# A change to a kernel

A Trainium2 kernel in raw Bass. Each change is traced through the code before it is run; then its result is given, and at the end why.

## The inputs

From the reference program:

~~~python
kernel_name = 'mk_decoder_preln_d1_seqx_r4_0d55a5'
~~~

The reference program's inputs, by name, type and shape:

~~~text
x: float32 [4, 1024, 256]
ctx_1024: float32 [4, 64, 256]
L0_attn_log_A: float32 [256, 64]
L0_attn_B_param: float32 [256, 64]
L0_attn_C_param: float32 [256, 64]
L0_attn_D_param: float32 [256]
L0_attn_log_dt: float32 [256]
L0_attn_ln_gamma: float32 [256]
L0_attn_ln_beta: float32 [256]
L0_attn_W_out: float32 [256, 256]
L0_attn_b_out: float32 [256]
L0_xattn_W_out: float32 [256, 256]
L0_xattn_b_out: float32 [256]
L0_ffn_w1_w: float32 [1024, 256]
L0_ffn_w1_s: float32 [1024]
L0_ffn_w2_w: float32 [1024, 256]
L0_ffn_w2_s: float32 [1024]
L0_ffn_h1_w: float32 [1024, 1024]
L0_ffn_h1_s: float32 [1024]
L0_ffn_h2_w: float32 [1024, 1024]
L0_ffn_h2_s: float32 [1024]
L0_ffn_w3_w: float32 [256, 1024]
L0_ffn_w3_s: float32 [256]
~~~

## The kernel

This version passes the check below. Parts that the changes do not touch are left out, as marked.

~~~python
import math
import numpy as np
import concourse.bass as bass
from concourse import mybir
from contextlib import ExitStack
F32 = mybir.dt.float32
F32R = mybir.dt.float32r
I32 = mybir.dt.int32
ACT = mybir.ActivationFunctionType
ALU = mybir.AluOpType
AX = mybir.AxisListType
P = 128
BATCH, T, DM = 4, 1024, 256
N = 64
L = 64
CH = T // L
BC = BATCH * CH
TOK = BATCH * T
TILES = TOK // P
KEYS, HEADS, HD = 64, 16, 16
HID = 1024
BLK = 512
NBLK = TOK // BLK
TPB = BLK // P
EPS = 1e-5
DH = DM // P
HC = HID // P
OCT = 8
GRP = 16
NGRP = P // GRP
# ... lines 31 to 37 stand in the diff
    def sb(name, shape, where):
        size = -(-4 * math.prod(shape[1:]) // 32) * 32
        at, take[where] = take[where], take[where] + size
        return nc.alloc_sbuf_tensor_at(name, shape, F32, offset=at)
    def sem(name):
        return ctx.enter_context(nc.semaphore(name))
    tok = nc.alloc_sbuf_tensor_at("tok", [P, BC, P], F32, offset=t["zone_a"])
    tok5 = tok[:, :, :].rearrange("p (b c) i -> p i b c", b=BATCH)
    GG = nc.alloc_sbuf_tensor_at("GG", [P, P, L], F32, offset=t["zone_a"] + 4 * P * BC)
    GGf = GG[:, :, :].rearrange("p d m -> p (d m)")
    EE = nc.alloc_sbuf_tensor_at("EE", [P, P, N], F32, offset=t["zone_e"])
    xres = nc.alloc_sbuf_tensor_at("xres", [P, TILES, DM], F32, offset=t["zone_b"])
    ring = sb("ring", [P, 4096], "c")
# ... lines 51 to 57 stand in the diff
    dec = sb("dec", [P, P, CH], "d")
    pk = sb("pk", [P, 6, P], "d")
    nat3 = sb("nat3", [P, 3, DH, N], "d")
    al2 = sb("al2", [P, 2, N], "d")
    w2 = sb("w2", [P, 2, N], "d")
    gam = sb("gam", [P, P], "d")
    bet = sb("bet", [P, P], "d")
    a64 = sb("a64", [P, P], "d")
    esc = sb("esc", [P, 1], "d")
    sv = sb("sv", [P, TILES], "d")
    rn = sb("rn", [P, 2, TILES], "d")
    spread = sb("spread", [P, 2, BC], "d")
    rs, ng = spread[:, 0, :], spread[:, 1, :]
    svn = sb("svn", [P, TILES], "d")
    rsm = sb("rsm", [P, TILES], "d")
    rsn = sb("rsn", [P, TILES], "d")
    ngn = sb("ngn", [P, TILES], "d")
# ... lines 75 to 82 stand in the diff
    alT = pair[3][:, 0:P]
# ... lines 84 to 99 stand in the diff
        sem("m_" + n) for n in ("dec0", "dec_rdy", "h_zero", "h_ps", "h_scan", "w_ps", "y_ps", "y_out"))
    y_t, y_tev, pr_ps, x1a, x1_st, base, base_b = (
        sem("m_" + n) for n in ("y_t", "y_tev", "pr_ps", "x1a", "x1_st", "base", "base_b"))
    w_in, k_in, wo_in, w_d, h1_d, h2_d, p0_ps = (sem("m_" + n) for n in ("w_in", "k_in", "wo_in", "w_d", "h1_d", "h2_d", "p0_ps"))
    def y_bank(i):
        return pair[2 if i in (1, 3) else 0][:, :]
    def p_bank(i):
        return pair[3 if i == 0 else 2 if i in (5, 7) else 1]
    def tt_load(e, g):
        for h in range(2):
            e.dma_start(TT[g % 4][L * h:L * h + L, :],
                        bass.AP(t["kr_h"], (8 * h + g) * (GRP * L), [[1, L], [1, GRP * L]])).then_inc(T_in[g % 4], 16)
    def entries_load(e, g):
        for h in range(2):
            e.dma_start(EE[L * h:L * h + L, GRP * g:GRP * g + GRP, :].rearrange("p d n -> p (d n)"),
                        bass.AP(t["alS_h"], (8 * h + g) * (GRP * N), [[0, L], [1, GRP * N]])).then_inc(E_in[g], 16)
    def sync_mixer(e):
        e.dma_start(nat3[:, :, :, :], a["coef"]).then_inc(coef_in, 16)
        e.dma_start(dtc[:, 0:2], a["log_dt"]).then_inc(coef_in, 16)
        for g in range(NBLK):
            e.dma_start(xres[:, 4 * g:4 * g + 4, :], a["x"][:, 4 * g:4 * g + 4, :]).then_inc(xr_in[g], 16)
            if g == 1:
                for row, c in ((0, P), (N, 0)):
                    e.dma_start(edit[row:row + 1, 0, :], a["Dp"][c:c + P].rearrange("(o d) -> o d", o=1)).then_inc(d_in, 16)
        e.wait_ge(coef, 2)
        for u in range(2):
            e.dma_start(alS[P * (1 - u):P * (2 - u), :], al2[:, u, :]).then_inc(al_st, 16)
        for g in range(8):
            e.dma_start(tok[:, 8 * g:8 * g + 8, :], a["xs"][:, 8 * g:8 * g + 8, :]).then_inc(x_in[g], 16)
# ... lines 129 to 157 stand in the diff
        e.dma_start(t["dh1"], a["h1"]).then_inc(h1_d, 16)
        e.wait_ge(w_d, 48)
        for n in ("w1", "w2", "w3"):
            e.dma_start(t[n].bitcast(F32), t["d" + n]).then_inc(w_in, 16)
    def sync_hidden(e):
        e.wait_ge(h1_d, 16)
        e.dma_start(t["h1"].bitcast(F32), t["dh1"]).then_inc(w_in, 16)
        e.dma_start(t["dh2"], a["h2"]).then_inc(h2_d, 16)
    def x1_store(e, i):
        e.wait_ge(x1a, i)
        e.dma_start(x1d[i], xres[:, 4 * i:4 * i + 4, :].rearrange("p j d -> p (j d)")).then_inc(x1_st, 16)
    def mask(e, g):
        e.wait_ge(T_in[g % 4], 32 * (g // 4 + 1))
        for h in range(2):
            e.wait_ge(t_mask, 2 * g + h)
            v = TT[g % 4][L * h:L * h + L, :].rearrange("p (d t) -> p d t", d=GRP)
            e.affine_select(out=v, in_=v, compare_op=ALU.is_ge, fill=0.0, base=L - 1,
                            pattern=[[0, GRP], [-1, L]], channel_multiplier=-1).then_inc(t_mask, 1)
    def bias(e, tile):
        e.wait_ge(base, tile + 1)
        e.tensor_tensor(xres[:, tile, :], xres[:, tile, :], bo[:, :], ALU.add).then_inc(base_b, 1)
# ... lines 179 to 211 stand in the diff
        for g, until in ((4, 0), (5, 0), (6, 0), (7, 4), (None, TILES)):
            for tile in range(done, until):
                bias(e, tile)
            done = until
            if g is not None:
                e.wait_ge(base_b, done)
                mask(e, g)
                e.wait_ge(t_mask, 2 * g + 2)
    def scalar(e):
        e.wait_ge(coef_in, 32)
        e.activation(dtc[:, 2:4], dtc[:, 0:2], ACT.Exp).then_inc(exps, 1)
        e.activation(natA, natA, ACT.Exp).then_inc(exps, 1)
        e.wait_ge(coef_t, 1)
        e.activation(pk[:, 0, :], alT, ACT.Exp, scale=-1.0).then_inc(pk_done, 1)
        for k in range(1, 6):
            e.activation(pk[:, k, :], alT, ACT.Exp, scale=-float(2 ** k)).then_inc(pk_done, 1)
# ... lines 228 to 240 stand in the diff
        def entry_exp(g):
            e.wait_ge(E_in[g], 32)
            v = EE[:, GRP * g:GRP * g + GRP, :].rearrange("p d n -> p (d n)")
# ... lines 244 to 266 stand in the diff
    def y_evac(e, i):
        e.wait_ge(y_t, i + 1)
        if i >= 4:
            e.wait_ge(pr_ps, i - 3)
# ... lines 271 to 276 stand in the diff
        e.tensor_tensor(natB, natB, natC, ALU.mult).then_inc(coef, 1)
        e.wait_ge(coef, 3)
        for u, h in enumerate((1, 0)):
# ... lines 280 to 287 stand in the diff
            e.wait_ge(g_row, k + 1)
            e.tensor_tensor(GG[:, :, L - 2 * n:L - n], GG[:, :, L - n:L], pk[:, k, :].unsqueeze(2).to_broadcast([P, P, n]), ALU.mult).then_inc(g_row, 1)
        def stats(first, until):
            for j in range(first, until):
# ... lines 292 to 305 stand in the diff
            here = slice(SB * b, SB * b + SB)
            e.wait_ge(powd, b + 1)
            e.scalar_tensor_tensor(rn[:, 1, here], mvn[:, here, 0], -1.0, rn[:, 0, here], ALU.mult, ALU.mult).then_inc(shift, 1)
            e.wait_ge(shift, b + 1)
            for h in range(2):
                for u in range(2):
                    e.tensor_copy(spread[L * h:L * h + L, :, 2 * SB * b + u:2 * SB * (b + 1):2], rn[L * u:L * u + L, :, here]).then_inc(spr, 1)
        def norms(b):
            e.wait_ge(spr, 4 * b + 4)
            for c in range(2 * SB * b + ACT_SHARE, 2 * SB * (b + 1)):
                if c % 8 == 0 or c == 2 * SB * b + ACT_SHARE:
                    e.wait_ge(x_in[c // 8], 16)
                e.tensor_scalar(tok[:, c, :], tok[:, c, :], rs[:, c:c + 1], ng[:, c:c + 1], ALU.mult, ALU.add).then_inc(z_dve, 1)
        def part(b, q):
            return tok[:, 2 * SB * b:2 * SB * (b + 1), 32 * q:32 * q + 32]
        def gamma(n):
            b, q = PARTS[n]
            e.wait_ge(z_rdy, ACT_SHARE * (b + 1))
            e.wait_ge(z_dve, (2 * SB - ACT_SHARE) * (b + 1))
            e.tensor_tensor(part(b, q), part(b, q), gam[:, 32 * q:32 * q + 32].unsqueeze(1).to_broadcast([P, 2 * SB, 32]), ALU.mult).then_inc(z_h, 1)
        def beta(n):
            b, q = PARTS[n]
            e.wait_ge(z_h, n + 1)
# ... lines 329 to 365 stand in the diff
        e.wait_ge(dec_rdy, 1)
        gamma(3)
        for o in range(NOCT):
            decay = dec[:, OCT * o:OCT * o + OCT, :].rearrange("p d c -> p (d c)")
            e.wait_ge(h_ps, o + 1)
            if o >= 2:
                e.wait_ge(y_ps, o - 1)
            for b in range(BATCH):
                seq = slice(OCT * CH * b, OCT * CH * (b + 1))
                ins = e.tensor_tensor_scan(scan[:, o % 2, seq], decay, hps[o % 2][:, seq], 0.0, ALU.mult, ALU.add)
            ins.then_inc(h_scan, 1)
            if o % 2 == 0 and 3 + o // 2 < len(PARTS):
# ... lines 378 to 384 stand in the diff
    def x1_add(e, i):
        e.wait_ge(base_b, 4 * i + 4)
        e.wait_ge(pr_ps, i + 1)
# ... lines 388 to 407 stand in the diff
                rhs = tok5[L * h:L * h + L, i, :, 0:CH - 1]
                rows = slice(N * (1 - h), N * (2 - h))
                out = hps[o % 2][rows, :].rearrange("p (b d c) -> p d b c", b=BATCH, d=OCT)[:, c, :, 1:CH]
                ins = e.matmul(out, EE[L * h:L * h + L, i, :], rhs, start=True, stop=True)
            return ins
        def within(o, c):
            i = OCT * o + c
            for h in range(2):
                rows = slice(L * h, L * h + L)
                ins = e.matmul(yps[o % 4][rows, c * BC:(c + 1) * BC], TT[o // 2 % 4][rows, (i % GRP) * L:(i % GRP + 1) * L], tok[rows, :, i], start=(c == 0), stop=False)
            return ins
        def carried(o, c):
            i = OCT * o + c
            for h in range(2):
                rows, other = slice(L * h, L * h + L), slice(N * (1 - h), N * (2 - h))
                ins = e.matmul(yps[o % 4][rows, c * BC:(c + 1) * BC], GG[other, i, :], scan[other, o % 2, :].rearrange("p (b d c) -> p d b c", b=BATCH, d=OCT)[:, c], start=False, stop=(c == OCT - 1))
            return ins
        e.wait_ge(z_b, 3)
        e.wait_ge(h_zero, 2)
        e.wait_ge(e_rdy, 1)
        for c in range(OCT):
            ins = state(0, c)
        ins.then_inc(h_ps, 1)
        for o in range(NOCT + 1):
            if o < NOCT and o % 2 == 0:
                e.wait_ge(t_mask, o + 2)
            if o + 1 < NOCT and o % 2 == 1:
                e.wait_ge(e_rdy, o // 2 + 2)
            if o + 1 < NOCT and o % 4 == 3:
                e.wait_ge(z_b, (4, 6, 8)[o // 4])
# ... lines 438 to 444 stand in the diff
                if c < OCT and o + 1 < NOCT:
                    ins = state(o + 1, c)
                    if c == OCT - 1:
                        ins.then_inc(h_ps, 1)
                if c < OCT and o < NOCT:
                    ins = within(o, c)
                    if c == OCT - 1:
                        ins.then_inc(w_ps, 1)
                if c == LAG and o >= 1:
                    e.wait_ge(w_ps, o)
                if c >= LAG and o >= 1:
                    ins = carried(o - 1, c - LAG)
                    if c == OCT + LAG - 1:
                        ins.then_inc(y_ps, 1)
    def y_turn(e, i):
        if i < 2:
            e.wait_ge(y_out, NOCT)
        else:
            e.wait_ge(y_tev, (1, 2, 3, 5, 6, 7)[i - 2])
        bank = y_bank(i)
        for c in range(8):
            ins = e.transpose(bank[:, c * P:(c + 1) * P], tok[:, 8 * i + c, :], rev[:, :])
        ins.then_inc(y_t, 1)
    def y_project(e, i, tiles=range(TPB)):
# ... lines 469 to 473 left out
        for j in tiles:
            for h in range(DH):
                ins = e.matmul(p_bank(i)[:, j * DM:(j + 1) * DM], yT[i % 4][:, h * BLK + j * P:h * BLK + (j + 1) * P],
                               woT[:, h, :], start=(h == 0), stop=(h == DH - 1))
# ... lines 478 to 481 left out
    return {"sync_mixer": sync_mixer, "sync_core": sync_core, "sync_hidden": sync_hidden, "gpsimd_prep": gpsimd_prep, "gpsimd_core": gpsimd_core, "scalar": scalar,
            "vector": vector, "tensor": tensor, "x1_store": x1_store, "y_evac": y_evac, "x1_add": x1_add, "y_turn": y_turn, "y_project": y_project,
            "x1_st": x1_st, "x1a": x1a, "w_in": w_in, "k_in": k_in, "w_d": w_d, "h2_d": h2_d, "pr_ps": pr_ps, "p0_ps": p0_ps, "y_tev": y_tev,
            "base_b": base_b, "h_scan": h_scan, "y_out": y_out, "xres": xres, "temps": take["d"]}
def layer_program(nc, ctx, a, t):
    m = mixer_parts(nc, ctx, a, t)
    take = {"a": t["zone_a"], "c": t["zone_c"], "d": t["zone_d"], "s": t["zone_s"]}
    def sb(name, shape, where, dt=F32):
        size = -(-4 * math.prod(shape[1:]) // 32) * 32
        at, take[where] = take[where], take[where] + size
        return nc.alloc_sbuf_tensor_at(name, shape, dt, offset=at)
    def sem(name):
        return ctx.enter_context(nc.semaphore(name))
    h1 = [sb("h1hi", [P, HC, BLK], "a", F32R), sb("h1lo", [P, HC, BLK], "a", F32R)]
    h2 = [sb("h2hi", [P, HC, BLK], "a", F32R), sb("h2lo", [P, HC, BLK], "a", F32R)]
    zT = [sb("zThi", [P, DH * BLK], "c", F32R), sb("zTlo", [P, DH * BLK], "c", F32R)]
    vb = sb("vbuf", [P, 2, BLK], "c")
    sg = sb("sg", [P, 2, BLK], "c")
# ... lines 500 to 502 left out
    qa = sb("qa", [P, DH, BLK], "d")
    prob = sb("prob", [P, 2, BLK], "d")
    pT = sb("pT", [P, 4, BLK], "d")
    kblk = sb("kblk", [P, BLK], "d")
# ... lines 507 to 518 left out
    pair, ident, scl = t["pair"], t["ident"], t["scl"]
    x1d, x2d = t["x1d"], t["x2d"]
    w1T, w2T, w3T, h1T, h2T, xwoT = (t[n] for n in ("w1T", "w2T", "w3T", "h1T", "h2T", "xW"))
    keysT = t["keys"]
    t_ps = [pair[3][:, 512 * k:512 * (k + 1)] for k in range(2)]
    h_ps = [pair[k // 2][:, 512 * (k % 2):512 * (k % 2) + 512] for k in range(4)]
    sc1, sc2, sch, sc3 = scl[:, 0:8], scl[:, 8:16], (scl[:, 16:24], scl[:, 24:32]), scl[:, 32:34]
    lead_prob = [nc.alloc_sbuf_tensor_at(f"lead_prob{k}", [P, 2, BLK], F32, offset=t["zone_a"] + 4 * P * BC + 4096 * k) for k in range(2)]
    assert m["temps"] <= t["zone_d"] + 22528
    names = ("x1_tile", "x2_tile", "wo_half", "h2_in", "xbo_in", "mk", "k_rdy", "v_rdy2", "vb0",
             "stat2", "aggr2", "var_rdy", "rstd", "nat_rdy", "nat_t", "x1b", "sc_ps", "mx", "sub", "exped", "summed", "rcp", "p_rdy",
             "p_t", "t_ev", "av", "wo_ps", "x2a", "x2_rdy", "z_hi", "z_lo", "mm", "sg_rdy", "v_rdy", "hi", "lo", "o_ev", "o_t", "fin1", "fin", "fin_b",
             "x1_in", "v_in", "xr_in", "x2_st", "out_st", "out_st_b", "step_v2", "step_s2", "checked", "folded", "col_st", "row_in", "flagged", "warm", "step_g2")
    S = {n: sem("f_" + n) for n in names}
# ... lines 533 to 542 left out
    def _(e):
        m["sync_mixer"](e)
        def attn_loads(j):
# ... lines 546 to 551 left out
            seq = j // (T // BLK)
# ... lines 553 to 557 left out
        def res_load(i):
# ... lines 559 to 561 left out
            e.dma_start(xr[:, :], blk_rows(x2d, i)).then_inc(S["xr_in"], 16)
        def out_store(i):
            for k in range(2):
                e.wait_ge(S[("fin", "fin_b")[k]], i + 1)
                e.dma_start(blk_rows(a["out"], i)[:, k * BLK:(k + 1) * BLK], xr[:, k * BLK:(k + 1) * BLK]).then_inc(S[("out_st", "out_st_b")[k]], 16)
        attn_loads(0)
        e.dma_start(xbo[:, :], a["xb"].partition_broadcast(P)).then_inc(S["xbo_in"], 16)
# ... lines 569 to 598 left out
    def _(e):
# ... lines 600 to 614 left out
        def out_bias(j):
            e.wait_ge(S["nat_rdy"], 8 * j + 4)
            for m in range(TPB):
                v = x1t[:, m * DM:(m + 1) * DM]
                e.tensor_tensor(v, v, xbo[:, :], ALU.add).then_inc(S["x1b"], 1)
        def keys(j):
            e.wait_ge(S["sc_ps"], 4 * j)
            for h in range(DH):
                src = keysT[:, bass.ds(j % NBLK // (T // BLK) * (DH * KEYS) + h * KEYS, KEYS)].unsqueeze(1).to_broadcast([P, 4, KEYS])
# ... lines 624 to 633 left out
        def body(i, attn):
# ... lines 635 to 639 left out
            if attn:
                values_clear(i + 1)
                out_bias(i + 1)
                keys(i + 2)
# ... lines 644 to 647 left out
        e.wait_ge(m["k_in"], 48)
        keys(0)
# ... lines 650 to 652 left out
        keys(1)
# ... lines 654 to 658 left out
    def _(e):
# ... lines 660 to 663 left out
        def q_evac(j):
            e.wait_ge(S["nat_t"], 2 * j + 1)
            e.activation(qa[:, :, :].rearrange("p a t -> p (a t)"), pair[3][:, :], ACT.Copy).then_inc(S["t_ev"], 1)
        def exp(j, u, n):
# ... lines 668 to 670 left out
            e.activation(v, v, ACT.Exp, scale=HD ** -0.5).then_inc(S["exped"], 1)
        def turn_evac(j, u):
            e.wait_ge(S["p_t"], 4 * j + (u + 1))
            first = u % 2 * 2 * P
            if u % 2 == 0:
                e.wait_ge(S["av"], 2 * j + u // 2)
            e.activation(pT[:, :, first:first + 2 * P].rearrange("p r (b t) -> p b r t", b=2),
                         pair[3][:, :].rearrange("p (b r t) -> p b r t", b=2, r=4), ACT.Copy).then_inc(S["t_ev"], 1)
        def av_evac(j, h):
            e.wait_ge(S["av"], 2 * j + (h + 1))
            e.activation(qa[:, h, :], t_ps[h], ACT.Copy).then_inc(S["t_ev"], 1)
        def z_evac(j):
            e.wait_ge(S["nat_t"], 2 * j + 2)
            for k in range(DH):
                e.activation(zT[0][:, k * BLK:(k + 1) * BLK], t_ps[k], ACT.Copy).then_inc(S["z_hi"], 1)
        def gated(i, attn):
            for m in range(HC + 1):
                if attn and m == 5:
                    q_evac(i + 1)
                if m < HC:
                    e.wait_ge(S["mm"], 26 * i + (m + 1))
                    e.wait_ge(S["v_rdy"], 8 * i + max(m - 1, 0))
                    e.activation(sg[:, m % 2, :], pair[m % 2][:, 0:512], ACT.Silu, scale=sc1[:, m:m + 1]).then_inc(S["sg_rdy"], 1)
                if m > 0:
                    e.wait_ge(S["v_rdy"], 8 * i + m)
                    e.activation(h1[0][:, m - 1, :], vb[:, (m - 1) % 2, :], ACT.Copy).then_inc(S["hi"], 1)
        def hidden(i, s):
# ... lines 698 to 702 left out
            e.activation(vb[:, s % 2, :], h_ps[s % 4], ACT.Gelu, scale=sc)
            e.activation(dst[0][:, m, :], h_ps[s % 4], ACT.Gelu, scale=sc).then_inc(S["hi"], 1)
        def out_evac(i, m):
            e.wait_ge(S["mm"], 26 * i + (25 + m))
            e.activation(sg[:, m, :], h_ps[m], ACT.Copy, scale=sc3[:, m:m + 1]).then_inc(S["o_ev"], 1)
# ... lines 708 to 749 left out
        e.wait_ge(m["k_in"], 48)
# ... lines 751 to 755 left out
    def _(e):
# ... lines 757 to 759 left out
        def stats(n):
            for m in range(TPB):
                e.bn_stats(st[:, m, :], x1t[:, m * DM:(m + 1) * DM]).then_inc(S["stat2"], 1)
            e.wait_ge(S["stat2"], 4 * n + 4)
            e.wait_ge(S["nat_rdy"], 4 * n)
            e.sem_inc(S["step_v2"], 1)
            for m in range(TPB):
                e.bn_aggr(mv[:, m, :], st[:, m, :]).then_inc(S["aggr2"], 1)
            e.wait_ge(S["aggr2"], 4 * n + 4)
            e.tensor_scalar_add(ve, mv[:, :, 1], EPS).then_inc(S["var_rdy"], 1)
# ... lines 770 to 774 left out
        def tile_stats(n, k):
            e.bn_stats(st[:, k, :], x1t[:, k * DM:(k + 1) * DM]).then_inc(S["stat2"], 1)
        def lead_variance(n):
            e.wait_ge(S["nat_rdy"], 4 * n)
            for k in range(TPB):
                e.wait_ge(S["stat2"], 4 * n + k + 1)
                e.bn_aggr(mv[:, k, :], st[:, k, :]).then_inc(S["aggr2"], 1)
            e.wait_ge(S["aggr2"], 4 * n + 4)
            e.tensor_scalar_add(ve, mv[:, :, 1], EPS).then_inc(S["var_rdy"], 1)
        def lead_x1():
            e.wait_ge(m["base_b"], 4)
            for k in range(TPB):
# ... lines 787 to 790 left out
                e.tensor_tensor(x1t[:, k * DM:(k + 1) * DM], pair[3][:, k * DM:(k + 1) * DM], m["xres"][:, k, :], ALU.add).then_inc(S["x1_tile"], 1)
                if k > 0:
                    e.wait_ge(S["x1_tile"], k)
                    tile_stats(0, k - 1)
            e.wait_ge(S["x1_tile"], TPB)
            tile_stats(0, TPB - 1)
            lead_variance(0)
        def lead_residual():
            e.wait_ge(S["x1b"], 4)
            for k in range(TPB):
# ... lines 801 to 803 left out
                e.tensor_tensor(v, pair[0][:, k * DM:(k + 1) * DM], v, ALU.add).then_inc(S["x2_tile" if k < TPB - 1 else "x2_rdy"], 1)
                if k > 0:
                    e.wait_ge(S["x2_tile"], k)
                    tile_stats(1, k - 1)
            e.wait_ge(S["x2_rdy"], 1)
            tile_stats(1, TPB - 1)
# ... lines 810 to 812 left out
        s4 = pair[2][:, :].rearrange("p (b h k) -> p b h k", b=2, h=8)
# ... lines 814 to 826 left out
        def normalised(j, u):
            e.wait_ge(S["exped"], 4 * j + (u + 1))
            p4 = pairwise(unit(j, u)[:, :, :])
            e.tensor_reduce(red[:, 1, :, :], p4, AX.X, ALU.add).then_inc(S["summed"], 1)
# ... lines 831 to 834 left out
        def residual(j):
            e.wait_ge(S["wo_ps"], j)
            e.wait_ge(S["x1b"], 4 * j + 4)
            e.tensor_tensor(x1t[:, :], pair[3][:, :], x1t[:, :], ALU.add).then_inc(S["x2_rdy"], 1)
            e.wait_ge(S["x2_rdy"], j + 1)
        def z_lo(j):
            for k in range(DH):
                here = slice(k * BLK, (k + 1) * BLK)
                e.wait_ge(S["z_hi"], DH * j + (k + 1))
                e.tensor_tensor(zT[1][:, here], t_ps[k], zT[0][:, here], ALU.subtract).then_inc(S["z_lo"], 1)
# ... lines 845 to 847 left out
        def checked(i, k):
            if k < 2:
                row = t[("h1", "h2")[k]][:, bass.ds(i, 1), :].rearrange("p a o -> p (a o)").bitcast(I32)
                parts = [(row[:, h * DM:(h + 1) * DM], DM) for h in range(4)]
# ... lines 852 to 864 left out
        def body(i, attn):
            j = i + 1
            if attn:
                e.wait_ge(S["x1_in"], 16 * j)
                stats(2 * j)
            for m in range(HC):
                e.wait_ge(S["sg_rdy"], 8 * i + (m + 1))
                e.wait_ge(S["lo"], 24 * i + max(m - 1, 0))
                e.scalar_tensor_tensor(vb[:, m % 2, :], pair[m % 2][:, 512:1024], sc2[:, m:m + 1], sg[:, m % 2, :],
# ... lines 874 to 883 left out
            for s in range(2 * HC):
# ... lines 885 to 891 left out
                if attn and s == 13:
                    residual(j)
                    stats(2 * j + 1)
# ... lines 895 to 906 left out
            e.wait_ge(S["xr_in"], 16 * i + 16)
            for k in range(2):
                here = slice(k * BLK, (k + 1) * BLK)
                e.wait_ge(S["o_t"], 2 * i + (k + 1))
                e.tensor_tensor(xr[:, here], pair[2][:, here], xr[:, here], ALU.add).then_inc(S[("fin", "fin_b")[k]], 1)
# ... lines 912 to 940 left out
    def _(e):
        m["tensor"](e)
        def turn_nat(n):
            e.wait_ge(S["nat_rdy"], 4 * n + 4)
            for k in range(DH):
                for m in range(TPB):
                    ins = e.transpose(pair[3][:, k * BLK + m * P:k * BLK + (m + 1) * P], nat[:, m, k * P:(k + 1) * P], ident[:, :])
            ins.then_inc(S["nat_t"], 1)
        def lead_turn(n):
            for k in range(TPB):
                e.wait_ge(S["nat_rdy"], 4 * n + k + 1)
                for h in range(DH):
                    ins = e.transpose(pair[3][:, h * BLK + k * P:h * BLK + (k + 1) * P], nat[:, k, h * P:(h + 1) * P], ident[:, :])
# ... lines 954 to 960 left out
        def scores(j, u):
# ... lines 962 to 972 left out
            for b in range(2):
                tile = 2 * (u % 2) + b
                for g in range(2):
                    ins = e.matmul(pair[2][:, g * BLK + b * 256:g * BLK + (b + 1) * 256], qa[64 * g:64 * g + 64, h, tile * P:(tile + 1) * P],
                                   kblk[64 * g:64 * g + 64, h * 256:(h + 1) * 256], start=True, stop=True)
            ins.then_inc(S["sc_ps"], 1)
        def turn_p(j, u):
            e.wait_ge(S["p_rdy"], 4 * j + (u + 1))
            e.wait_ge(S["t_ev"], 7 * j + (1 + u + u // 2))
            for b in range(2):
                for r in range(4):
                    c = b * 256 + r % 2 * P
                    ins = e.transpose(pair[3][:, b * BLK + r * P:b * BLK + (r + 1) * P], unit(j, u)[:, r // 2, c:c + P], ident[:, :])
# ... lines 986 to 994 left out
        def project(j):
            e.wait_ge(S["t_ev"], 7 * j + 7)
            for m in range(TPB):
                for k in range(DH):
                    ins = e.matmul(pair[3][:, m * DM:(m + 1) * DM], qa[:, k, m * P:(m + 1) * P], xwoT[:, k, :], start=(k == 0), stop=(k == DH - 1))
            ins.then_inc(S["wo_ps"], 1)
        def lead_project(k):
# ... lines 1002 to 1006 left out
            for n in range(TPB):
                ins = e.matmul(pair[0][:, n * DM:(n + 1) * DM], qa[:, k, n * P:(n + 1) * P], xwoT[:, k, :], start=(k == 0 and n % 2 == 0), stop=(k == DH - 1 and n % 2 == 1))
                if k == DH - 1 and n % 2 == 1:
                    ins.then_inc(S["wo_half"], 1)
        def gated_first(i):
            e.wait_ge(S["z_hi"], DH * i + DH)
            e.wait_ge(S["o_ev"], 2 * i)
            for g, w in enumerate((w1T, w2T)):
                for part in range(2):
                    if g == 0 and part == 1:
                        e.wait_ge(S["z_lo"], DH * i + DH)
                    for k in range(DH):
                        ins = e.matmul(pair[0][:, 512 * g:512 * g + 512], w[:, k, 0:P], zT[part][:, k * BLK:(k + 1) * BLK],
                                       start=(k == 0 and part == 0), stop=(k == DH - 1 and part == 1))
            ins.then_inc(S["mm"], 1)
        def gated(i, m):
# ... lines 1023 to 1027 left out
            for g, w in enumerate((w1T, w2T)):
                for k in range(DH):
                    for part in range(2):
                        ins = e.matmul(pair[m % 2][:, 512 * g:512 * g + 512], w[:, k, m * P:(m + 1) * P], zT[part][:, k * BLK:(k + 1) * BLK],
# ... lines 1032 to 1055 left out
        def turn_out(i):
            for k in range(DH):
                e.wait_ge(S["o_ev"], 2 * i + (k + 1))
                for m in range(TPB):
                    ins = e.transpose(pair[2][:, m * DM + k * P:m * DM + (k + 1) * P], sg[:, k, m * P:(m + 1) * P], ident[:, :])
# ... lines 1061 to 1086 left out
        first, second = range(TPB // 2), range(TPB // 2, TPB)
        e.wait_ge(m["k_in"], 48)
# ... lines 1089 to 1097 left out
        y_project(e, 2, first)
# ... lines 1099 to 1107 left out
        y_project(e, 4, first)
# ... lines 1109 to 1116 left out
        y_project(e, 6, first)
# ... lines 1118 to 1120 left out
        y_project(e, 7, first)
# ... lines 1122 to 1127 left out
def exact_weights_program(nc, ctx, a, t):
    def sb(name, shape, dt=F32):
        return ctx.enter_context(nc.sbuf_tensor(name, shape, dt))
    def sem(name):
        return ctx.enter_context(nc.semaphore(name))
    turned = {n: t[n].bitcast(F32) for n in ("w1", "w2", "w3", "h1", "h2")}
    ha = sb("haX", [P, HC, BLK])
    hb = sb("hbX", [P, HC, BLK])
    zT = sb("zTX", [P, DH * BLK])
    xt = sb("xtX", [P, TPB * DM])
    nat = sb("natX", [P, TPB, DM])
    sg = sb("sgX", [P, 2, BLK])
# ... lines 1140 to 1143 left out
    pair, ident, scl = t["pair"], t["ident"], t["scl"]
    h_ps = [pair[k // 2][:, 512 * (k % 2):512 * (k % 2) + 512] for k in range(4)]
    sc1, sc2, sch, sc3 = scl[:, 0:8], scl[:, 8:16], (scl[:, 16:24], scl[:, 24:32]), scl[:, 32:34]
    x_in, half, stat, aggr, var_rdy, rstd, nat_rdy, nat_t, z_rdy = (sem("x" + n) for n in (
        "x_in", "half", "stat", "aggr", "var_rdy", "rstd", "nat_rdy", "nat_t", "z_rdy"))
    mm, sg_rdy, gate_rdy, act_rdy, o_ev, o_t, fin, out_st, step_v, step_t = (sem("x" + n) for n in (
# ... lines 1150 to 1156 left out
    def _(e):
# ... lines 1158 to 1165 left out
    def _(e):
# ... lines 1167 to 1173 left out
    def _(e):
        with e.If(needed(e)):
            with e.Fori(0, NBLK) as i:
                e.wait_ge(nat_t, i + 1)
                e.activation(zT[:, :], pair[3][:, :], ACT.Copy).then_inc(z_rdy, 1)
                for m in range(HC):
                    e.wait_ge(mm, 26 * i + (m + 1))
                    e.wait_ge(gate_rdy, 8 * i + max(m - 1, 0))
                    e.activation(sg[:, m % 2, :], pair[m % 2][:, 0:512], ACT.Silu, scale=sc1[:, m:m + 1]).then_inc(sg_rdy, 1)
                for s in range(2 * HC):
                    m = s % HC
                    e.wait_ge(mm, 26 * i + (HC + s + 1))
                    e.activation((hb if s < HC else ha)[:, m, :], h_ps[s % 4], ACT.Gelu, scale=sch[s // HC][:, m:m + 1]).then_inc(act_rdy, 1)
                for m in range(DH):
                    e.wait_ge(mm, 26 * i + (25 + m))
                    e.activation(sg[:, m, :], h_ps[m], ACT.Copy, scale=sc3[:, m:m + 1]).then_inc(o_ev, 1)
    @block.vector
    def _(e):
        with e.If(needed(e)):
            with e.Fori(0, NBLK) as i:
                e.wait_ge(x_in, 16 * i + 16)
                for m in range(TPB):
                    e.bn_stats(st[:, m, :], xt[:, m * DM:(m + 1) * DM]).then_inc(stat, 1)
                e.wait_ge(stat, 4 * i + 4)
                e.sem_inc(step_v, 1)
                for m in range(TPB):
                    e.bn_aggr(mv[:, m, :], st[:, m, :]).then_inc(aggr, 1)
                e.wait_ge(aggr, 4 * i + 4)
# ... lines 1202 to 1205 left out
                for m in range(HC):
                    e.wait_ge(sg_rdy, 8 * i + (m + 1))
                    e.scalar_tensor_tensor(ha[:, m, :], pair[m % 2][:, 512:1024], sc2[:, m:m + 1], sg[:, m % 2, :], ALU.mult, ALU.mult).then_inc(gate_rdy, 1)
                e.wait_ge(o_t, i + 1)
                e.tensor_tensor(xt[:, :], pair[1][:, :], xt[:, :], ALU.add).then_inc(fin, 1)
    @block.tensor
    def _(e):
        with e.If(needed(e)):
# ... lines 1214 to 1217 left out
            with e.Fori(0, NBLK) as i:
                e.wait_ge(nat_rdy, 4 * i + 4)
                for k in range(DH):
                    for m in range(TPB):
                        ins = e.transpose(pair[3][:, k * BLK + m * P:k * BLK + (m + 1) * P], nat[:, m, k * P:(k + 1) * P], ident[:, :])
                ins.then_inc(nat_t, 1)
                for m in range(HC):
# ... lines 1225 to 1231 left out
                    for g, n in enumerate(("w1", "w2")):
                        ins = product(turned[n], lambda k: zT[:, k * BLK:(k + 1) * BLK], m, DH, pair[m % 2][:, 512 * g:512 * g + 512])
# ... lines 1234 to 1247 left out
                for m in range(TPB):
                    for k in range(DH):
                        ins = e.transpose(pair[1][:, m * DM + k * P:m * DM + (k + 1) * P], sg[:, k, m * P:(m + 1) * P], ident[:, :])
                ins.then_inc(o_t, 1)
def decoder_layer(nc, a):
    with ExitStack() as ctx:
        t = {}
        t["ident"] = ctx.enter_context(nc.sbuf_tensor("ident", [P, P], F32))
        t["pair"] = [ctx.enter_context(nc.psum_tensor(f"pair{k}", [P, 1024], F32)) for k in range(4)]
        t["flag"] = ctx.enter_context(nc.sbuf_tensor("flag", [1, 1], I32))
        kr_h = nc.dram_tensor("kernel_rows", [1, DM * L + L], F32, kind="Internal")
        al_h = nc.dram_tensor("alpha_rows", [DM, N], F32, kind="Internal")
        t["kr_h"], t["kr"], t["alS_h"], t["alS"] = kr_h, kr_h.ap(), al_h, al_h.ap()
# ... lines 1261 to 1263 left out
        for n, shape in (("scl", [P, 4 * HC + DH]), ("xW", [P, DH, DM]), ("keys", [P, BATCH * DH * KEYS])):
            h = ctx.enter_context(nc.sbuf_tensor(n, shape, F32))
            t[n] = h[tuple(slice(None) for _ in shape)]
# ... lines 1267 to 1289 left out
def layouts(x, ctx_1024, L0_attn_log_A, L0_attn_B_param, L0_attn_C_param, L0_attn_D_param, L0_attn_log_dt, L0_attn_ln_gamma,
# ... lines 1291 to 1293 left out
    out["x"] = np.asarray(x).reshape(TILES, P, DM).transpose(1, 0, 2)
    out["xs"] = np.asarray(x).reshape(BC, L, DH, P).transpose(2, 1, 0, 3).reshape(P, BC, P)
    out["ctx"] = np.asarray(ctx_1024)
    out["keys"] = np.asarray(ctx_1024).reshape(BATCH, KEYS, DH, P).transpose(3, 0, 2, 1).reshape(P, BATCH * DH * KEYS)
    out["coef"] = np.stack([np.asarray(v).reshape(DH, P, N) for v in (L0_attn_log_A, L0_attn_B_param, L0_attn_C_param)]).transpose(2, 0, 1, 3)
    out["log_dt"] = columns(L0_attn_log_dt)
    out["Dp"], out["gamma"], out["beta"] = L0_attn_D_param, L0_attn_ln_gamma, L0_attn_ln_beta
    out["ab"], out["xb"] = L0_attn_b_out, L0_xattn_b_out
    out["aW"], out["xW"] = turned(L0_attn_W_out, DH), turned(L0_xattn_W_out, DH)
    out["w1"], out["w2"], out["w3"] = turned(L0_ffn_w1_w, DH), turned(L0_ffn_w2_w, DH), turned(L0_ffn_w3_w, HC)
    out["h1"], out["h2"] = turned(L0_ffn_h1_w, HC), turned(L0_ffn_h2_w, HC)
    out["scl"] = np.concatenate([columns(v) for v in (L0_ffn_w1_s, L0_ffn_w2_s, L0_ffn_h1_s, L0_ffn_h2_s, L0_ffn_w3_s)], axis=1)
# ... lines 1306 to 1319 left out
~~~

## The check

Each version is built for the chip and then run in the instruction-level simulator with its race detector on. The run must end, and the outputs must be finite and agree with the reference within bounds. A version can fail by a data race, a semaphore race, a deadlock, NaN or inf, wrong values, a read of memory that it has not written, or a refusal by the build. The simulator fills memory that was never written with NaN and refuses most reads of bytes that still belong to an earlier tile.

## Change 1, to the kernel above

~~~diff
--- before.py
+++ after.py
@@ -31,7 +31,8 @@
 NOCT = P // OCT
 SB = 16
 LAG = 2
-ACT_SHARE = 20
+ACT_SHARE = 18
+ACT_STATS = (4, 16)
 PARTS = ((0, 0), (0, 1), (1, 0), (1, 1), (0, 2), (1, 2), (0, 3), (1, 3))
 def mixer_parts(nc, ctx, a, t):
     take = {"c": t["zone_c"], "d": t["zone_d"], "s": t["zone_s"]}
@@ -51,7 +52,7 @@
     woT = sb("woT", [P, DH, DM], "c")
     bo = sb("bo", [P, DM], "c")
     rev = sb("rev", [P, P], "c")
-    ones = sb("ones", [P, 32], "c")
+    pick = sb("pick", [P, 35], "c")
     stn = sb("stn", [P, TILES, 6], "d")
     mvn = sb("mvn", [P, TILES, 2], "d")
     scan = nc.alloc_sbuf_tensor_at("scan", [P, 2, BLK], F32, offset=t["x1t_at"])
@@ -75,8 +76,9 @@
     mhalf = sb("mhalf", [P, TILES], "d")
     edit = sb("edit", [P, 2, P], "d")
     dtc = sb("dtc", [P, 4], "d")
+    tsum = sb("tsum", [P, 2, SB], "d")
     TT = [ring[:, 1024 * k:1024 * (k + 1)] for k in range(4)]
-    ksb = ring[:, :].rearrange("p (a m) -> p a m", a=8)
+    ksb = ring[:, 0:1024].rearrange("p (a m) -> p a m", a=2)
     yT = [ring[:, 1024 * k:1024 * (k + 1)] for k in range(4)]
     natA, natB, natC = nat3[:, 0], nat3[:, 1], nat3[:, 2]
     pair = t["pair"]
@@ -84,16 +86,18 @@
     wT = pair[3][:, 512:512 + P]
     hps = [pair[1][:, 512 * k:512 * (k + 1)] for k in range(2)]
     yps = [pair[k][:, 512 * h:512 * (h + 1)] for k in (2, 0) for h in range(2)]
-    kps = [[pair[k][:, 512 * h:512 * (h + 1)] for h in range(2)] for k in (2, 0)]
+    kps = [pair[2][:, 512 * h:512 * (h + 1)] for h in range(2)]
+    junk = [pair[0][:, DM * k:DM * (k + 1)] for k in range(4)]
     ident = t["ident"]
     kr, alS, x1d = t["kr"], t["alS"], t["x1d"]
     coef_in, bc_in, d_in = (sem("m_" + n) for n in ("coef_in", "bc_in", "d_in"))
     x_in, E_in, xr_in = ([sem(f"m_{n}{g}") for g in range(8)] for n in ("x_in", "E_in", "xr_in"))
-    const, exps, coef, al_st, coef_t, pk_done, g_row, d_add = (
-        sem("m_" + n) for n in ("const", "exps", "coef", "al_st", "coef_t", "pk_done", "g_row", "d_add"))
+    const, exps, coef, al_st, coef_t, pk_done, g_row, d_add, w_row, g_back = (
+        sem("m_" + n) for n in ("const", "exps", "coef", "al_st", "coef_t", "pk_done", "g_row", "d_add", "w_row", "g_back"))
     k_ps, k_ev, kr_pad, e_rdy, t_mask = (sem("m_" + n) for n in ("k_ps", "k_ev", "kr_pad", "e_rdy", "t_mask"))
     kr_st = sem("m_kr_st")
     T_in = [sem(f"m_T_in{k}") for k in range(4)]
+    t_sum, t_mean, t_var = (sem("m_" + n) for n in ("t_sum", "t_mean", "t_var"))
     stat, aggr, sv_rdy, powd, shift, spr, z_rdy, z_dve, z_h, z_b, natural, nat_v = (
         sem("m_" + n) for n in ("stat", "aggr", "sv_rdy", "powd", "shift", "spr", "z_rdy", "z_dve", "z_h", "z_b", "natural", "nat_v"))
     dec0, dec_rdy, h_zero, h_ps, h_scan, w_ps, y_ps, y_out = (
@@ -129,29 +133,28 @@
         for v, dst in ((a["gamma"], gam), (a["beta"], bet)):
             for h in range(2):
                 e.dma_start(dst[L * h:L * h + L, :], v[P * h:P * h + P].partition_broadcast(L)).then_inc(bc_in, 16)
+        for h in range(2):
+            e.wait_ge(k_ev, h + 1)
+            for r in range(4):
+                c = (1 - h) * (P * L) + 2048 * r
+                e.dma_start(kr[0, c:c + 2048].rearrange("(q m) -> q m", q=4), ksb[r:P:32, h, :]).then_inc(kr_st, 16)
         e.wait_ge(al_st, 32)
-        for g in range(2):
-            entries_load(e, g)
-        e.dma_start(bo[:, :], a["ab"].partition_broadcast(P)).then_inc(wo_in, 16)
-        e.dma_start(woT[:, :, :], a["aW"]).then_inc(wo_in, 16)
-        for v in range(4):
-            for h in range(2):
-                u = 2 * v + h
-                e.wait_ge(k_ev, u + 1)
-                c = (1 - h) * (P * L) + v * 2048
-                e.dma_start(kr[0, c:c + 2048].rearrange("(q m) -> q m", q=4), ksb[0:P:32, u, :]).then_inc(kr_st, 16)
-        for n in ("xW", "keys", "scl"):
-            e.dma_start(t[n], a[n]).then_inc(k_in, 16)
+        entries_load(e, 0)
         e.wait_ge(kr_st, 128)
         e.wait_ge(kr_pad, 16)
         for g in range(4):
             tt_load(e, g)
-        for g in range(2, NGRP):
-            entries_load(e, g)
+            if g > 0:
+                entries_load(e, g)
+        e.dma_start(bo[:, :], a["ab"].partition_broadcast(P)).then_inc(wo_in, 16)
+        e.dma_start(woT[:, :, :], a["aW"]).then_inc(wo_in, 16)
+        for n in ("xW", "keys", "scl"):
+            e.dma_start(t[n], a[n]).then_inc(k_in, 16)
     def sync_core(e):
         for g in range(4, NGRP):
             e.wait_ge(w_ps, 2 * (g - 4) + 2)
             tt_load(e, g)
+            entries_load(e, g)
         e.wait_ge(h_ps, NOCT)
         for n in ("w1", "w2", "w3"):
             e.dma_start(t["d" + n], a[n]).then_inc(w_d, 16)
@@ -179,33 +182,47 @@
     def gpsimd_prep(e):
         e.memset(ident[:, :], 0.0).then_inc(const, 1)
         e.memset(rev[:, :], 0.0).then_inc(const, 1)
-        e.memset(ones[:, :], 1.0).then_inc(const, 1)
+        e.memset(pick[:, :], 0.0).then_inc(const, 1)
         e.memset(mhalf[:, :], -0.5).then_inc(const, 1)
         for h in range(2):
             e.wait_ge(const, 4 + h)
             e.iota(esc[L * h:L * h + L, :], [[0, 1]], base=-L, channel_multiplier=1, allow_small_or_imprecise_dtypes=True).then_inc(const, 1)
         e.wait_ge(const, 6)
+        e.memset(pick[:, 3:4], 1.0).then_inc(const, 1)
+        e.wait_ge(const, 7)
         e.affine_select(out=ident[:, :], in_=ident[:, :], compare_op=ALU.not_equal, fill=1.0, base=0,
                         pattern=[[-1, P]], channel_multiplier=1).then_inc(const, 1)
         for h in range(2):
             blk = rev[64 * h:64 * h + 64, 64 * h:64 * h + 64]
-            e.wait_ge(const, 7 + h)
+            e.wait_ge(const, 8 + h)
             e.affine_select(out=blk, in_=blk, compare_op=ALU.not_equal, fill=1.0, base=-63,
                             pattern=[[1, 64]], channel_multiplier=1).then_inc(const, 1)
-        e.wait_ge(const, 9)
+        e.wait_ge(const, 10)
         e.dma_start(kr[:, DM * L:DM * L + L], rev[0:1, L:2 * L]).then_inc(kr_pad, 16)
-        for b in range(2):
+        def power(b):
             here = slice(SB * b, SB * b + SB)
             e.wait_ge(sv_rdy, b + 1)
             e.tensor_tensor(rn[:, 0, here], sv[:, here], mhalf[:, 0:SB], ALU.pow).then_inc(powd, 1)
-        mask(e, 0)
-        e.wait_ge(t_mask, 2)
+        e.wait_ge(d_in, 32)
+        e.wait_ge(g_row, 7)
+        e.wait_ge(w_row, 2)
+        for row in (0, N):
+            v = GG[row:row + 1, :, L - 1]
+            e.tensor_tensor(v, v, edit[row:row + 1, 0, :], ALU.add).then_inc(d_add, 1)
+        e.wait_ge(d_add, 2)
+        power(0)
+        e.wait_ge(k_ps, 1)
+        e.wait_ge(powd, 1)
+        for row in (0, N):
+            e.tensor_copy(GG[row:row + 1, :, L - 1], edit[row:row + 1, 1, :]).then_inc(g_back, 1)
+        e.wait_ge(g_back, 2)
+        power(1)
+        for g in range(4):
+            mask(e, g)
+        e.wait_ge(t_mask, 8)
         e.wait_ge(nat_v, 1)
         e.tensor_tensor(rsm[:, :], svn[:, :], mhalf[:, :], ALU.pow).then_inc(natural, 1)
         e.wait_ge(natural, 1)
-        for g in range(1, 4):
-            mask(e, g)
-        e.wait_ge(t_mask, 8)
     def gpsimd_core(e):
         e.wait_ge(wo_in, 32)
         done = 0
@@ -228,13 +245,31 @@
         e.activation(a64[:, :], alT, ACT.Exp, scale=-float(L)).then_inc(pk_done, 1)
         e.wait_ge(pk_done, 7)
         e.activation(dec[:, :, 1:CH], a64[:, :].unsqueeze(2).to_broadcast([P, P, CH - 1]), ACT.Copy).then_inc(dec_rdy, 1)
-        def row_evac(v):
-            e.wait_ge(k_ps, v + 1)
+        e.wait_ge(g_row, 1)
+        for row in (0, N):
+            e.activation(edit[row:row + 1, 1, :], GG[row:row + 1, :, L - 1], ACT.Copy).then_inc(w_row, 1)
+        def tile_stats(first, until):
+            here, n = slice(first, until), until - ACT_STATS[0]
+            e.wait_ge(xr_in[first // 4], 16)
+            if n > 4:
+                e.wait_ge(t_var, n - 4)
+            for j in range(first, until):
+                e.activation(junk[j % 4], xres[:, j, :], ACT.Copy, accum_out=tsum[:, 0, j:j + 1]).then_inc(t_sum, 1)
+            e.wait_ge(t_sum, n)
+            e.activation(tsum[:, 1, here], tsum[:, 0, here], ACT.Copy, scale=-1.0 / (16 * DM)).then_inc(t_mean, 1)
+            e.activation(mvn[:, here, 0], tsum[:, 0, here], ACT.Copy, scale=1.0 / DM).then_inc(t_mean, 1)
+            e.wait_ge(t_mean, n // 2)
+            for j in range(first, until):
+                e.activation(junk[j % 4], xres[:, j, :], ACT.Square, bias=tsum[:, 1, j:j + 1], scale=1.0 / 16, accum_out=mvn[:, j, 1:2]).then_inc(t_var, 1)
+        def row_evac():
+            e.wait_ge(k_ps, 1)
             for h in range(2):
-                e.activation(ksb[:, 2 * v + h, :], kps[v % 2][h], ACT.Copy).then_inc(k_ev, 1)
+                e.activation(ksb[:, h, :], kps[h], ACT.Copy).then_inc(k_ev, 1)
         def norm_apply(b):
             e.wait_ge(spr, 4 * b + 4)
             for c in range(2 * SB * b, 2 * SB * b + ACT_SHARE):
+                if c == 6:
+                    row_evac()
                 if c % 8 == 0:
                     e.wait_ge(x_in[c // 8], 16)
                 e.activation(tok[:, c, :], tok[:, c, :], ACT.Identity, bias=ng[:, c:c + 1], scale=rs[:, c:c + 1]).then_inc(z_rdy, 1)
@@ -244,23 +279,22 @@
             e.activation(v, v, ACT.Exp, scale=esc[:, :]).then_inc(e_rdy, 1)
         def residual_base(j):
             e.activation(xres[:, j, :], xres[:, j, :], ACT.Identity, bias=ngn[:, j:j + 1], scale=rsn[:, j:j + 1]).then_inc(base, 1)
-        for v in range(4):
-            row_evac(v)
-        e.wait_ge(const, 9)
+        for first in range(*ACT_STATS, 4):
+            tile_stats(first, first + 4)
+        e.wait_ge(const, 10)
         norm_apply(0)
-        entry_exp(0)
         norm_apply(1)
-        for g in range(1, 3):
+        for g in range(3):
             entry_exp(g)
         done = 0
         for o in range(NOCT):
             e.wait_ge(y_ps, o + 1)
             e.activation(tok[:, :, OCT * o:OCT * o + OCT], yps[o % 4].rearrange("p (i c) -> p c i", i=OCT), ACT.Copy).then_inc(y_out, 1)
-            if o % 2 == 0 and 3 + o // 2 < NGRP:
+            if o % 2 == 1 and 3 + o // 2 < NGRP:
                 entry_exp(3 + o // 2)
-            if o == 2:
+            if o == 5:
                 e.wait_ge(natural, 3)
-            until = 0 if o < 2 else min(2 * o - 2 + max(0, o - 8), TILES)
+            until = 0 if o < 5 else min(3 * (o - 4), TILES)
             for j in range(done, until):
                 residual_base(j)
             done = until
@@ -271,6 +305,9 @@
         e.activation(yT[i % 4].rearrange("p (h c t) -> p c h t", h=DH, c=8),
                      y_bank(i).rearrange("p (c h t) -> p c h t", c=8, h=DH), ACT.Copy).then_inc(y_tev, 1)
     def vector(e):
+        for k in range(2):
+            e.memset(hps[k], 0.0).then_inc(h_zero, 1)
+        e.memset(dec[:, :, 0], 0.0).then_inc(dec0, 1)
         e.wait_ge(exps, 2)
         for u, h in enumerate((1, 0)):
             e.tensor_scalar(al2[:, u, :], natA[:, h, :], dtc[:, 2 + h:3 + h], None, ALU.mult).then_inc(coef, 1)
@@ -280,8 +317,6 @@
             e.tensor_scalar(w2[:, u, :], natB[:, h, :], dtc[:, 2 + h:3 + h], None, ALU.mult).then_inc(coef, 1)
         e.wait_ge(coef_t, 1)
         e.tensor_copy(GG[:, :, L - 1:L], wT.unsqueeze(2)).then_inc(g_row, 1)
-        for row in (0, N):
-            e.tensor_copy(edit[row:row + 1, 1, :], wT[row:row + 1, :]).then_inc(d_add, 1)
         def double(k):
             n = 2 ** k
             e.wait_ge(pk_done, k + 1)
@@ -292,14 +327,20 @@
                 if j % 4 == 0:
                     e.wait_ge(xr_in[j // 4], 16)
                 e.bn_stats(stn[:, j, :], xres[:, j, :]).then_inc(stat, 1)
+                n = j if j < SB else j - (ACT_STATS[1] - ACT_STATS[0])
                 if j % SB >= 2:
-                    e.wait_ge(stat, j - 1)
+                    e.wait_ge(stat, n - 1)
                     e.bn_aggr(mvn[:, j - 2, :], stn[:, j - 2, :]).then_inc(aggr, 1)
+        def last_two(b):
+            until, n = (ACT_STATS[0], TILES)[b], ACT_STATS[0] + SB * b
+            for j in (until - 2, until - 1):
+                e.wait_ge(stat, n - (until - 1 - j))
+                e.bn_aggr(mvn[:, j, :], stn[:, j, :]).then_inc(aggr, 1)
         def variances(b):
-            for j in (SB * b + SB - 2, SB * b + SB - 1):
-                e.wait_ge(stat, j + 1)
-                e.bn_aggr(mvn[:, j, :], stn[:, j, :]).then_inc(aggr, 1)
-            e.wait_ge(aggr, SB * b + SB)
+            n = ACT_STATS[0] + SB * b
+            if b == 0:
+                e.wait_ge(t_var, ACT_STATS[1] - ACT_STATS[0])
+            e.wait_ge(aggr, n)
             here = slice(SB * b, SB * b + SB)
             e.tensor_scalar(sv[:, here], mvn[:, here, 1], 1.0 + EPS, EPS * EPS, ALU.mult, ALU.add).then_inc(sv_rdy, 1)
         def spreads(b):
@@ -329,37 +370,26 @@
             e.tensor_tensor(part(b, q), part(b, q), bet[:, 32 * q:32 * q + 32].unsqueeze(1).to_broadcast([P, 2 * SB, 32]), ALU.add).then_inc(z_b, 1)
         for k in range(4):
             double(k)
-        stats(0, 4)
-        double(4)
-        stats(4, 8)
-        double(5)
-        e.wait_ge(d_in, 32)
-        e.wait_ge(d_add, 2)
-        e.wait_ge(g_row, 7)
-        for row in (0, N):
-            v = GG[row:row + 1, :, L - 1]
-            e.tensor_tensor(v, v, edit[row:row + 1, 0, :], ALU.add).then_inc(d_add, 1)
-        stats(8, 16)
+        stats(0, ACT_STATS[0])
+        last_two(0)
+        for k in range(4, 6):
+            double(k)
+        stats(SB, SB + 4)
         variances(0)
-        stats(16, 26)
+        stats(SB + 4, SB + 12)
         spreads(0)
-        stats(26, 32)
+        stats(SB + 12, TILES)
+        last_two(1)
         variances(1)
         e.tensor_scalar(svn[:, :], mvn[:, :, 1], EPS, None, ALU.add).then_inc(nat_v, 1)
-        for k in range(2):
-            e.memset(hps[k], 0.0).then_inc(h_zero, 1)
         norms(0)
         spreads(1)
-        e.wait_ge(k_ps, 4)
-        for row in (0, N):
-            e.tensor_copy(GG[row:row + 1, :, L - 1], edit[row:row + 1, 1, :]).then_inc(g_row, 1)
-        e.memset(dec[:, :, 0], 0.0).then_inc(dec0, 1)
         e.wait_ge(bc_in, 64)
         gamma(0)
-        norms(1)
         beta(0)
         gamma(1)
         beta(1)
+        norms(1)
         gamma(2)
         beta(2)
         e.wait_ge(dec0, 1)
@@ -378,7 +408,7 @@
                 beta(3 + o // 2)
             elif o % 2 == 1 and 4 + o // 2 < len(PARTS):
                 gamma(4 + o // 2)
-            if o == 1:
+            if o == 4:
                 e.wait_ge(natural, 1)
                 e.tensor_scalar(rsn[:, :], rsm[:, :], 1.0, None, ALU.add).then_inc(natural, 1)
                 e.scalar_tensor_tensor(ngn[:, :], mvn[:, :, 0], -1.0, rsm[:, :], ALU.mult, ALU.mult).then_inc(natural, 1)
@@ -388,20 +418,23 @@
         v = xres[:, 4 * i:4 * i + 4, :].rearrange("p j d -> p (j d)")
         e.tensor_tensor(v, p_bank(i)[:, :], v, ALU.add).then_inc(x1a, 1)
     def tensor(e):
-        e.wait_ge(const, 9)
+        e.wait_ge(const, 10)
         e.wait_ge(coef, 5)
         e.transpose(alT, al2[:, :, :].rearrange("p u n -> p (u n)"), ident[:, :])
         e.transpose(wT, w2[:, :, :].rearrange("p u n -> p (u n)"), ident[:, :]).then_inc(coef_t, 1)
         e.wait_ge(g_row, 7)
-        e.wait_ge(d_add, 4)
+        e.wait_ge(d_add, 2)
         for v in range(4):
-            if v >= 2:
-                e.wait_ge(k_ev, 2 * v - 2)
             for q in range(4):
                 for h in range(2):
                     c = (v * 32 + q * 8) * L
-                    ins = e.matmul(kps[v % 2][h][32 * q:32 * q + 32, :], ones[N * h:N * h + N, 0:32], GGf[N * h:N * h + N, c:c + 8 * L], start=True, stop=True)
-            ins.then_inc(k_ps, 1)
+                    ins = e.matmul(kps[h][32 * q:32 * q + 32, :], pick[N * h:N * h + N, 3 - v:35 - v], GGf[N * h:N * h + N, c:c + 8 * L], start=(v == 0), stop=(v == 3))
+        ins.then_inc(k_ps, 1)
+        e.wait_ge(pk_done, 7)
+        e.wait_ge(w_row, 2)
+        e.wait_ge(z_b, 2)
+        for _ in range(3):
+            e.matmul(pair[3][:, 0:BLK], ident[:, :], GGf[:, 0:BLK], start=True, stop=True)
         def state(o, c):
             i = OCT * o + c
             for h in range(2):
@@ -438,7 +471,7 @@
             if o >= 1:
                 e.wait_ge(h_scan, o)
             if o == 1:
-                e.wait_ge(g_row, 9)
+                e.wait_ge(g_back, 2)
             if 4 <= o < NOCT:
                 e.wait_ge(y_out, o - 3)
             for c in range(OCT + LAG):
~~~

### Trace

1. The hunks, in order.
- `ACT_SHARE` goes 20→18; `ACT_STATS = (4, 16)` is new.
- `ones` becomes `pick` [P,35] in zone c; `tsum` is added to zone d.
- `ksb` shrinks to ring columns 0:1024. `kps` is the two banks of pair[2]; `junk` is four quarters of pair[0].
- New semaphores are `w_row`, `g_back`, `t_sum`, `t_mean` and `t_var`.
- Sync queue: kernel-row stores come first, and entry and weight loads move later.
- GpSimd: the `const` count grows to 10, and it takes over the D edit, its undo and the mask order.
- ScalarE: `w_row` copies, `tile_stats`, one `row_evac` inside `norm_apply(0)`, later entry exps and residual base.
- VectorE: early memsets, fewer stats, reordered norms.
- TensorE: accumulating kernel-row matmuls, three spare matmuls, a `g_back` wait.

2. Space. Zone d sums to 768+256 (stn, mvn), 8192 (dec), 3072 (pk), 1536 (nat3), 5×512 (al2, w2, gam, bet, a64), 32, 128, 256, 512, 4×128, 128, 1024, 32 and 128 (tsum), which is 19136. The assert allows 22528. Zone c grows from 20096 to 20128 bytes; its limit is in lines left out.

3. `pick` and `const`. Four memsets give 4 and two iotas give 6. The memset of `pick[:, 3:4]` waits 6 and gives 7, ident waits 7 and gives 8, and the rev blocks wait 8 and 9 and give 10. TensorE and ScalarE wait 10, so every byte of `pick` is written before use.

4. Kernel-row matmuls. Window `pick[.., 3-v:35-v]` has its one at local column v: v=0 uses 3:35 and column 0, v=3 uses 0:32 and column 3. Output row 32q+v thus receives the sum for c=(32v+8q)L, and the other rows receive zero. Could the `start` at v=0, q=3 clear the bits of q=0? The Trainium skill's PSUM page says a first matmul clears the bank only in the quadrants that it writes. The q tiles are separate quadrants and the h tiles separate banks, so v=1..3 accumulate. One `k_ps` increment sits on the last matmul, and matmuls complete in program order by the TensorE page.

5. Stores. `ksb[r:P:32, h, :]` has partitions r, r+32, r+64, r+96, which are q=0..3 of row v=r. They go to (1-h)·8192+2048r as [4,512], the same placement as before. Eight stores give `kr_st` 128, the awaited value. `TT[0]` overlaps `ksb`, and its load follows that wait. `k_ev` reaches 2; the sync queue waits for 1 and 2.

6. Could the sync queue's wait on `k_ev` deadlock? `row_evac` runs at c=6 of `norm_apply(0)`, which needs `spr` 4, x_in[0] and `k_ps` 1. The xs, x, Dp, gamma and beta loads are all issued earlier. `k_ps` needs `g_row` 7 (one copy plus six doubles) and `d_add` 2 from GpSimd, which needs `w_row` 2; ScalarE gives that before `tile_stats`. GpSimd's `power(0)` needs `sv_rdy` 1, which depends on neither `k_ev` nor `k_ps`. The chain has no cycle.

7. D edit and undo. `w_row` saves column L-1 after `g_row` 1; the doubles write only columns below L-1. GpSimd adds after `g_row` 7 and `w_row` 2, and restores after `k_ps` 1. The operands are SBUF, so they are legal for GpSimd. `carried` begins at o=1 behind `g_back` 2.

8. The spare matmuls read `GGf[:, 0:512]`, which includes column L-1. Does the restore race with them? Their printed waits are `pk_done` 7, `w_row` 2 and `z_b` 2, with no `g_back`. `z_b` 2 comes from `beta(1)`, and on VectorE `spreads(1)` precedes it with `wait_ge(powd, 2)`. GpSimd issues `power(1)` only after `wait_ge(g_back, 2)`. The restore is therefore ordered before the read. The output overwrites the alT bank, whose ScalarE readers all finish by `pk_done` 7; wT lies in the other bank of pair[3].

9. `tile_stats`. Groups 4, 8, 12 give n=4, 8, 12. `t_sum` waits are 4, 8, 12; `t_mean` gains 2 per group and waits 2, 4, 6; `t_var` is awaited at 4 and 8 before junk is reused. The bias is -mean/16 and the scale 1/16, so the sum of squares is the variance over 256; the mean uses 1/DM. `tsum` has 16 columns and j stops at 15. Junk is fp32 in PSUM, which ScalarE may write. TensorE first writes pair[0] at o=2; it has passed `t_mask`, which GpSimd raises after `power(0)`, after `sv_rdy`, after `t_var` 12. No bank conflict follows.

10. VectorE counts. Tiles 0..3 give stat 4; `last_two(0)` waits 3 and 4; aggr is 4. Tile 16 is stat 5, and j=18 has n=6 and waits 5, correct for aggregating tile 16. At j=31, n=19 waits 18 for tile 29. `last_two(1)` waits 19 and 20; aggr is 20 = 4+16. `variances(0)` also waits `t_var` 12, which covers the means through the `t_mean` wait.

11. Norms. ScalarE takes 18 and VectorE 14 per half, matching the `gamma` waits. `gamma(0)` and `gamma(1)` are half 0, so moving `norms(1)` behind them is sound; `gamma(2)` comes after it and needs 36 and 28. `hps` and `dec` memsets are earlier, but nobody else uses those bytes before `h_zero` and `dec0`.

12. Entries. Exps 0..2 come first, then 3..7 at o=1,3,5,7,9. TensorE at o=5 needs `e_rdy` 4, given after `y_ps` 2; at o=13 it needs 8, given after `y_ps` 10. Loads 4..7 wait `w_ps` 2, 4, 6, 8, reached in loops 1, 3, 5, 7. No cycle appears.

13. Residual. `natural` 1 follows four masks; VectorE adds two at o=4 and ScalarE waits 3 at o=5. `until` runs 3, 6, …, and 33 capped to 32 at o=15. GpSimd's `mask(7)` needs base 4, met at o=6, while TensorE needs `t_mask` 16 at o=14. The moved `wo_in` and `k_in` loads keep printed waits of 32 and 48.

14. No fault follows from the printed lines. The riskiest new access is the spare matmuls' read of GG, closed by `e.wait_ge(g_back, 2)` ahead of `power(1)`. The residual doubt is the 32 bytes of zone c and the accumulator output of a Copy. The forecast is a pass.

Verdict before the run: it passes the check (chance of passing: 83 in 100).

### Result

The version passed the check. It also gave the right result on a Trainium2 chip.

## Why change 1 passed

A near version failed with a data race:

~~~text
RaceCondition: Serialization hazard (Pool instruction with Q7 core 4 reading SBUF partitions 64-79 then Pool instruction with Q7 core 0 reading SBUF partitions 64-79): the earlier instruction is Pool instruction #19 and engine Pool is only synchronized with Pool instructions through #18 when the current instruction issues; two Q7 cores both reading, or both writing, the same 16 SBUF partitions at the same time can corrupt data and hang the Pool engine (seen on trn2 hardware). Make the Pool engine wait for the earlier instruction's completion before it issues the current one.
Earlier instruction:
[cut]
~~~

From that version to this one:

~~~diff
--- before.py
+++ after.py
@@ -213,4 +213,5 @@
         power(0)
         e.wait_ge(k_ps, 1)
+        e.wait_ge(powd, 1)
         for row in (0, N):
             e.tensor_copy(GG[row:row + 1, :, L - 1], edit[row:row + 1, 1, :]).then_inc(g_back, 1)
~~~

It holds at the GpSimd undo of the D edit. `power(0)` spans all 128 partitions from start 0, so core 4 serves 64-79. The next copies read `edit[row:row + 1, 1, :]` and write `GG[row:row + 1, :, L - 1]` for `row in (0, N)`; at row 64 both operands start at 64, so core 0 serves them. Two cores then touch the same 16 partitions.

The line that keeps them apart is `e.wait_ge(powd, 1)`: `powd` is raised when `power(0)` completes. `e.wait_ge(k_ps, 1)` gives no such order, because TensorE's increment depends on `d_add` 2, which precedes `power(0)`.

The near version lacks only that line. Its message says core 4 reading 64-79 is followed by core 0 reading 64-79, with Pool synchronised only through #18 and the earlier instruction being #19. The message as cut does not name the pair, but the one added line waits for `power(0)` alone and the version then passes, so the pair is `power(0)` and the copy at row `N`.

The GPSIMD page supplies that consecutive Pool instructions are no barrier between cores; the message supplies that two reads of one 16-partition group already count. The neighbouring shifts of start are closed likewise: `e.wait_ge(d_add, 2)` before `power(0)`, `e.wait_ge(g_back, 2)` before `power(1)`. The near version on a chip: not run.

The trace in hindsight. The forecast was right, though the deciding place went untested. Step 7 checks the undo against other engines and closes "so they are legal for GpSimd", but never sets the row-64 copy beside `power(0)` on the same engine. Step 14 names the spare matmuls as riskiest; the near version shows the Pool start-partition shift was the tighter spot. Step 8's chain through `g_back` 2 and `powd` 2 stands on recount. Step 2 leaves zone c's limit to lines left out; the run shows no harm from the 32 bytes, and the chip's right result settles step 14's doubt about the accumulator output of a Copy.

To carry over. When a change adds one-row GpSimd instructions next to full-height ones, count the Q7 cores from each operand's start partition, and look for a wait on the earlier instruction's own completion wherever two cores meet on the same 16 partitions.
